# A change to a kernel

A Trainium2 kernel in raw Bass. Each change is traced through the code before it is run; then its result is given, and at the end why.

## The inputs

The reference program's inputs, by name, type and shape:

~~~text
L0_attn_x: float32 [4, 2048, 256]
L0_attn_norm_w: float32 [256]
L0_attn_norm_b: float32 [256]
L0_attn_in_proj_w: float32 [1024, 256]
L0_attn_conv_w_f: float32 [512, 1, 4]
L0_attn_conv_b_f: float32 [512]
L0_attn_x_proj_w_f: float32 [48, 512]
L0_attn_dt_proj_w_f: float32 [512, 16]
L0_attn_dt_proj_b_f: float32 [512]
L0_attn_A_log_f: float32 [512, 16]
L0_attn_D_f: float32 [512]
L0_attn_conv_w_r: float32 [512, 1, 4]
L0_attn_conv_b_r: float32 [512]
L0_attn_x_proj_w_r: float32 [48, 512]
L0_attn_dt_proj_w_r: float32 [512, 16]
L0_attn_dt_proj_b_r: float32 [512]
L0_attn_A_log_r: float32 [512, 16]
L0_attn_D_r: float32 [512]
L0_attn_out_proj_w: float32 [256, 512]
L0_ffn_attn_norm_w: float32 [256]
L0_ffn_ffn_norm_w: float32 [256]
L0_ffn_wq: float32 [256, 256]
L0_ffn_wk: float32 [64, 256]
L0_ffn_wv: float32 [64, 256]
L0_ffn_wo: float32 [256, 256]
L0_ffn_gate_w: float32 [8, 256]
L0_ffn_expert_w: float32 [8, 256, 256]
~~~

## The kernel

This version passes the check below. Parts that the changes do not touch are left out, as marked.

~~~python
import concourse.bass as bass
from concourse import mybir
from contextlib import ExitStack
F32 = mybir.dt.float32
BF16 = mybir.dt.bfloat16
ALU = mybir.AluOpType
ACT = mybir.ActivationFunctionType
AX = mybir.AxisListType
P = 128
C = 256
CK = C // P
CH = 512
# ... lines 13 to 17 left out
DI, DS, DTR = 512, 16, 16
DM = DI // P
TAPS = 4
HALO = TAPS - 1
WIN = CH + 2 * HALO
UNITS = DM * DS
class Phase:
# ... lines 25 to 28 left out
    def sb(self, name, shape, dtype=F32):
        return self.ctx.enter_context(self.nc.sbuf_tensor(f"{self.tag}_{name}", shape, dtype))
    def sem(self, name):
        self.sems.append(self.nc.alloc_semaphore(f"{self.tag}_{name}"))
        return self.sems[-1]
# ... lines 34 to 44 left out
def hold(eng, sem, value, passed):
    eng.wait_ge(sem, value)
    eng.sem_inc(passed, 1)
def rows(ap, i):
    return ap[bass.ds(i * CH, CH), :].rearrange("(t p) c -> p t c", p=P)
def cols(ap, i):
    return ap[:, bass.ds(i * CH, CH)].rearrange("(m p) t -> p m t", p=P)
def make_constants(nc, ident):
    with Phase(nc, "const") as ph:
        made = ph.sem("made")
# ... lines 55 to 63 left out
    NC = S // CH
# ... lines 65 to 67 left out
        sb, sem = ph.sb, ph.sem
        xs = sb("xs", [P, TT, C])
        tn = sb("tn", [P, TT, C])
        an = sb("an", [P, TT, C])
# ... lines 72 to 88 left out
        dve_passed, sp_passed = sem("dve_passed"), sem("sp_passed")
        t_ready, t_stored, a_ready = sem("t_ready"), sem("t_stored"), sem("a_ready")
        aT_ps, aT_sb, q_ps, k_ps, v_ps = sem("aT_ps"), sem("aT_sb"), sem("q_ps"), sem("k_ps"), sem("v_ps")
        high, rest, mid, low, v_ready = sem("high"), sem("rest"), sem("mid"), sem("low"), sem("v_ready")
        stored = sem("stored")
# ... lines 94 to 151 left out
                def split(i):
                    dve.wait_ge(q_ps, i + 1)
                    dve.wait_ge(high, 2 * i + 1)
                    nc.vector.tensor_tensor(qr[:, :, :], psum[:, 2:4, :], q3[:, 0, :, :], ALU.subtract).then_inc(rest, 1)
                    dve.wait_ge(high, 2 * i + 2)
                    nc.vector.tensor_tensor(kr[:, :], psum[0:KW, 4, :], k3[:, 0, :], ALU.subtract).then_inc(rest, 1)
                    dve.wait_ge(stored, STORES * i)
                    dve.wait_ge(mid, 2 * i + 1)
                    nc.vector.tensor_tensor(q3[:, 2, :, :], qr[:, :, :], q3[:, 1, :, :], ALU.subtract).then_inc(low, 1)
                    dve.wait_ge(mid, 2 * i + 2)
                    nc.vector.tensor_tensor(k3[:, 2, :], kr[:, :], k3[:, 1, :], ALU.subtract).then_inc(low, 1)
# ... lines 163 to 229 left out
def attention(nc, tag, psum, ident, qp, kp, v_in, ao, B, S):
    NT_Q = S // P
    NQB = S // CH
    N = B * KVH
    MROWS = REP * NT_Q
    NBUF = 3
# ... lines 236 to 244 left out
    NP = len(pieces)
    PB = 4
# ... lines 247 to 258 left out
    before = [0]
# ... lines 260 to 277 left out
    place = {use: n for n, use in enumerate(uses)}
# ... lines 279 to 292 left out
    with Phase(nc, tag) as ph:
        sb, sem = ph.sb, ph.sem
# ... lines 295 to 297 left out
        E = sb("e", [P, PB, REP, CH])
        O = sb("o", [P, CH])
        on = sb("on", [P, TT, REP, HD])
# ... lines 301 to 307 left out
        made, loaded = sem("made"), [sem(f"loaded{p}") for p in range(NBUF)]
        m_ps, m_red, n_max, mT_ps = sem("m_ps"), sem("m_red"), sem("n_max"), sem("mT_ps")
        m_high, m_rest, m_mid, m_low, m_in = sem("m_high"), sem("m_rest"), sem("m_mid"), sem("m_low"), sem("m_in")
        sp_passed, pool_passed, pe_passed = sem("sp_passed"), sem("pool_passed"), sem("pe_passed")
        s_ps, e_ready, masked, pv = sem("s_ps"), sem("e_ready"), sem("masked"), sem("pv")
        o_sb, oT_ps, recip, normed, stored = sem("o_sb"), sem("oT_ps"), sem("recip"), sem("normed"), sem("stored")
        BANK_O = 4
# ... lines 315 to 324 left out
                def load(it, par):
                    q, k, v = Q[par], K[par], V[par]
                    row = 0
                    for n in (3, 2, 1):
                        src = qp[bass.ds(it * REP, REP), 0:n, :, :]
                        sp.dma_start(q[row:row + n * HD, :, :], src.rearrange("h p d t -> (p d) h t")).then_inc(loaded[par], 16)
                        for r in range(n):
                            sp.dma_start(k[row + r * HD:row + (r + 1) * HD, :],
                                         kp[bass.ds(it, 1), 3 - n, :, :].rearrange("o d t -> (o d) t")).then_inc(loaded[par], 16)
                        row += n * HD
                    sp.dma_start(v[:, :, 0:HD], v_in[bass.ds(it, 1), :, :].rearrange("o (n p) d -> p (o n) d", p=P)
                                 ).then_inc(loaded[par], 16)
# ... lines 337 to 340 left out
                def store(it, qb):
                    b, g = it // KVH, it % KVH
                    sp.wait_ge(normed, it * NQB + qb + 1)
                    sp.dma_start(ao[bass.ds(b * S + qb * CH, CH), bass.ds(g * REP * HD, REP * HD)]
                                 .rearrange("(t p) c -> p t c", p=P),
                                 on[:, :, :, :].rearrange("p t h d -> p t (h d)")).then_inc(stored, 16)
# ... lines 347 to 547 left out
                def split(it):
                    dve.wait_ge(m_high, it + 1)
                    nc.vector.tensor_tensor(mr[:, :], psum[0:MROWS, turn_bank(("max", 0)), 0:P], m3[:, 0, :], ALU.subtract).then_inc(m_rest, 1)
                    dve.wait_ge(m_mid, it + 1)
                    nc.vector.tensor_tensor(m3[:, 2, :], mr[:, :], m3[:, 1, :], ALU.subtract).then_inc(m_low, 1)
# ... lines 553 to 581 left out
def ffn_out(nc, tag, psum, ident, ao, t_in, x, x_out, w_norm, woT, gateT, expT, n_chunks):
    NP = NE // 2
    GATE = 13
    ADDED0 = 6
    with Phase(nc, tag) as ph:
        sb, sem = ph.sb, ph.sem
# ... lines 588 to 598 left out
        lg, ex, sel = (sb(n, [P, TT, NE]) for n in ("lg", "ex", "sel"))
# ... lines 600 to 609 left out
        w_in, ones, masks, sp_passed = sem("w_in"), sem("ones"), sem("masks"), sem("sp_passed")
# ... lines 611 to 615 left out
        e_ps, added, r_ready, stored = sem("e_ps"), sem("added"), sem("r_ready"), sem("stored")
        BANK_A, BANK_O, BANK_L, BANKS_E = 0, 2, 2, (4, 5, 6, 7)
# ... lines 618 to 627 left out
                def load(i, par, first=False):
                    if not first:
                        hold(sp, aT_ps, i, sp_passed)
                        hold(sp, h_ready, 2 * i, sp_passed)
                    sp.dma_start(aos[:, :, :], rows(ao, i)).then_inc(at_in, 16)
                    sp.dma_start(ts[:, :, :], rows(t_in, i)).then_inc(at_in, 16)
                    if not first:
                        sp.wait_ge(r_ready, TT * (i - 1))
                    sp.dma_start(xs[par][:, :, :], rows(x, i)).then_inc(x_in[par], 16)
# ... lines 637 to 817 left out
def mamba_in(nc, tag, psum, ident, x, base, xp, zs, w_norm, b_norm, inT, B, S):
    NC = S // CH
    n_chunks = B * NC
    with Phase(nc, tag) as ph:
        sb, sem = ph.sb, ph.sem
        xs = sb("xs", [P, TT, C])
        sn = sb("sn", [P, TT, C])
        an = sb("an", [P, TT, C])
        bs = sb("bs", [P, TT, C])
# ... lines 827 to 836 left out
        dve_passed, sp_passed = sem("dve_passed"), sem("sp_passed")
        s_ready, a_ready, b_ready, b_stored = sem("s_ready"), sem("a_ready"), sem("b_ready"), sem("b_stored")
        aT_ps, aT_sb, x_ps, z_ps = sem("aT_ps"), sem("aT_sb"), sem("x_ps"), sem("z_ps")
        x_ready, z_ready, stored, zeroed = sem("x_ready"), sem("z_ready"), sem("stored"), sem("zeroed")
        with nc.Block() as block:
# ... lines 842 to 867 left out
            def _(dve):
                nc.vector.memset(zero[:, :, :], 0.0).then_inc(zeroed, 1)
                def norm(i):
# ... lines 871 to 891 left out
                    for t in range(TT):
                        dve.wait_ge(s_ready, TT * i + t + 1)
                        nc.vector.tensor_scalar(an[:, t, :], sn[:, t, :], rs[:, 1, t:t + 1], None,
                                                ALU.mult).then_inc(a_ready, 1)
                    dve.wait_ge(b_stored, 16 * i)
                    nc.vector.tensor_tensor(bs[:, :, :], xs[:, :, :], sn[:, :, :], ALU.add).then_inc(b_ready, 1)
                norm(0)
                def chunk(i, last):
                    if not last:
                        norm(i + 1)
                    dve.wait_ge(stored, 32 * i)
# ... lines 903 to 907 left out
            def _(pe):
                pe.wait_ge(w_in, 48)
                def chunk(i, last):
                    pe.wait_ge(aT_sb, CK * i)
                    for t in range(TT):
                        pe.wait_ge(a_ready, TT * i + t + 1)
                        for k in range(CK):
                            ins = nc.tensor.transpose(psum[:, k, t * P:(t + 1) * P], an[:, t, k * P:(k + 1) * P],
                                                      ident[:, :])
                    ins.then_inc(aT_ps, 1)
                    pe.wait_ge(aT_sb, CK * (i + 1))
                    for m in range(DM):
                        for half, bank, read, made in ((0, 2, x_ready, x_ps), (1, 4, z_ready, z_ps)):
                            if not (isinstance(i, int) and i == 0 and m < 2):
# ... lines 922 to 926 left out
                            ins.then_inc(made, 1)
# ... lines 928 to 934 left out
            def _(act):
# ... lines 936 to 940 left out
                def chunk(i, last):
                    act.wait_ge(aT_ps, i + 1)
                    act.wait_ge(z_ps, DM * i)
                    for k in range(CK):
                        nc.scalar.activation(aT[:, k, :], psum[:, k, :], ACT.Identity, scale=wn[:, k:k + 1],
                                             bias=bn[:, k:k + 1]).then_inc(aT_sb, 1)
                    if not last:
                        root(i + 1)
                    act.wait_ge(stored, 32 * i)
                    for m in range(DM):
                        act.wait_ge(z_ps, DM * i + m + 1)
                        nc.scalar.activation(zo[:, m, :], psum[:, 4 + m % 2, :], ACT.Silu).then_inc(z_ready, 1)
                root(0)
                looped(act, n_chunks, chunk)
def mamba_scan(nc, tag, psum, ident, reverse, xp, zs, y_other, y_out, conv_w, conv_b, xprojT, dtT, dt_b, a_log, d_w, B, S):
# ... lines 956 to 979 stand in the diff
        u = [sb(f"u{p}", [P, DM, CH]) for p in range(2)]
        dt = [sb(f"dt{p}", [P, DM, CH]) for p in range(2)]
        du = [sb(f"du{p}", [P, DM, CH]) for p in range(2)]
# ... lines 983 to 996 stand in the diff
        if reverse:
            yi = sb("yi", [P, DM, CH])
        cw, cb, tb, dw = sb("cw", [P, DM, TAPS]), sb("cb", [P, DM]), sb("tb", [P, DM]), sb("dw", [P, DM])
        cwd = sb("cwd", [P, DM, TAPS, P])
        dwd = sb("dwd", [P, DM, P])
# ... lines 1002 to 1022 stand in the diff
            if B > 1:
# ... lines 1024 to 1029 stand in the diff
                def load(i):
                    at = place(i)
                    sp.dma_start(win[:, :, :], xp[:, bass.ds(at // NC, 1), bass.ds((at % NC) * CH, WIN)]
                                 .rearrange("(m p) o t -> p m (o t)", p=P)).then_inc(win_in, 16)
# ... lines 1034 to 1062 stand in the diff
            def _(pool):
# ... lines 1064 to 1092 stand in the diff
            def _(pe):
# ... lines 1094 to 1182 stand in the diff
            def _(act):
                act.wait_ge(w_in, 112)
# ... lines 1185 to 1235 stand in the diff
                split(0, 0)
                middle(0, 0)
                for m in range(DM):
# ... lines 1239 to 1302 stand in the diff
                        ins = nc.vector.tensor_scalar(cwd[:, m, j, :], ident[:, :], cw[:, m, j:j + 1], None, ALU.mult)
                ins.then_inc(diags, 1)
                for m in range(DM):
                    ins = nc.vector.tensor_scalar(dwd[:, m, :], ident[:, :], dw[:, m:m + 1], None, ALU.mult)
# ... lines 1307 to 1370 stand in the diff
        ys = [sb(f"ys{p}", [P, DM, CH]) for p in range(2)]
        bs = [sb(f"bs{p}", [P, TT, C]) for p in range(2)]
        res = sb("res", [P, TT, C])
        wo = sb("wo", [P, DM, C])
        w_in, loaded = sem("w_in"), [sem("loaded_even"), sem("loaded_odd")]
        o_ps, added, stored = sem("o_ps"), sem("added"), sem("stored")
# ... lines 1377 to 1380 left out
        with nc.Block() as block:
            @block.sync
            def _(sp):
                def load(i, par, at):
                    sp.dma_start(ys[par][:, :, :], cols(y_in, at)).then_inc(loaded[par], 16)
                    sp.dma_start(bs[par][:, :, :], rows(base, at)).then_inc(loaded[par], 16)
                load(0, 0, 0)
                load(1, 1, 1)
                sp.dma_start(wo[:, :, :], outT.rearrange("(m p) n -> p m n", p=P)).then_inc(w_in, 16)
                def step(i, par):
                    sp.wait_ge(added, 2 * (i + 1))
                    sp.dma_start(rows(x_out, i), res[:, :, :]).then_inc(stored, 16)
                    load(i + 2, par, (i + 2) % n_chunks)
                phase_steps(sp, step)
                sp.wait_ge(stored, 16 * n_chunks)
# ... lines 1396 to 1411 left out
            def _(dve):
                def step(i, par):
                    dve.wait_ge(stored, 16 * i)
                    dve.wait_ge(loaded[par], 32 * (i // 2 + 1))
                    for n in range(2):
                        dve.wait_ge(o_ps, 2 * i + n + 1)
                        nc.vector.tensor_tensor(res[:, 2 * n:2 * n + 2, :],
                                                psum[:, 2 * par + n, :].rearrange("p (t c) -> p t c", t=2),
                                                bs[par][:, 2 * n:2 * n + 2, :], ALU.add).then_inc(added, 1)
                phase_steps(dve, step)
def macaron_block(nc, x, out, f, m, B, S):
    NT, N = B * S, B * S // CH
    scratch = lambda name, shape, dtype=F32: nc.dram_tensor(name, shape, dtype, kind="Internal").ap()
# ... lines 1425 to 1430 left out
    base = scratch("base", (NT, C))
    xp = scratch("xp", (DI, B, S + 2 * HALO))
    zs, y, yz = (scratch(n, (DI, NT)) for n in ("zs", "y", "yz"))
    with ExitStack() as ctx:
        psum = ctx.enter_context(nc.psum_tensor("psum", [P, 8, CH], F32))
        ident = ctx.enter_context(nc.sbuf_tensor("ident", [P, P], F32))
# ... lines 1437 to 1443 left out
        for tag, reverse, other, to in (("f", False, None, y), ("r", True, y, yz)):
# ... lines 1445 to 1448 left out
def kernel(**inputs):
# ... lines 1450 to 1453 left out
    B, S, _ = a["L0_attn_x"].shape
# ... lines 1455 to 1457 left out
    data = {"x": np.ascontiguousarray(a["L0_attn_x"].reshape(B * S, C))}
# ... lines 1459 to 1472 left out
    for part, arrays in (("", data), ("f_", ffn), ("m_", mamba)):
        aps[part] = {k: nc.dram_tensor(f"in_{part}{k}", w.shape, mybir.dt.from_np(w.dtype), kind="ExternalInput").ap()
# ... lines 1475 to 1480 left out
~~~

## The check

Each version is built for the chip and then run in the instruction-level simulator with its race detector on. The run must end, and the outputs must be finite and agree with the reference within bounds. A version can fail by a data race, a semaphore race, a deadlock, NaN or inf, wrong values, a read of memory that it has not written, or a refusal by the build. The simulator fills memory that was never written with NaN and refuses most reads of bytes that still belong to an earlier tile. The race detector takes semaphore waits and drains, with what follows from them, as order. Queue order serves between TensorE's matmuls and transposes, except in the row-tile case below; on another engine it does not order a compute instruction's write after an earlier compute instruction's read, whatever the distance. It also counts as data races, when nothing orders them, two engines on one PSUM bank and 32-partition quadrant, reads included; two matmuls from different row tiles of one tiling mode into one bank and quadrant; and two Pool instructions in which different Q7 cores both read or both write the same 16 partitions, the cores being counted from each operand's start partition. A wait on an engine's compute instruction covers its earlier compute instructions. Most reads of SBUF or PSUM bytes last written under another tensor's name are refused, padding included.

## Change 1, to the kernel above

~~~diff
--- before.py
+++ after.py
@@ -956,24 +956,24 @@
     NC = S // CH
     N = B * NC
     BC = 2 * DS
-    SEG = CH + 1
-    NH, CB = 4, 4
-    POOL_N = ()
-    assert NC % 2 == 0 and DS % NH == DS % CB == 0 and len(POOL_N) % 2 == 0 and all(n >= 3 for n in POOL_N)
+    UNIT = [(n, m) for n in range(DS) for m in range(DM)]
+    NH, NCS = 4, 8
+    POOL_N = (3, 6, 9, 12, 15)
     DVE_N = [n for n in range(DS) if n not in POOL_N]
-    data = slice(0, CH) if reverse else slice(1, SEG)
-    SEED = CH if reverse else 0
-    LAST = 0 if reverse else CH
+    assert NC % 2 == 0 and DS % NH == DS % NCS == 0 and all(n >= 3 for n in POOL_N)
+    LAST = 0 if reverse else CH - 1
     flip = slice(None, None, -1) if reverse else slice(None)
-    X0 = 4
-    row_bank = lambda n: 6 + n % 2
-    TAP_SLOTS, S_SILU, S_X, S_DT, S_EXP, S_DU = 7, 8, 9, 10, 12, 13
-    tap_slot = [z * TAP_SLOTS // (TAPS * DM) for z in range(TAPS * DM)]
-    def db_place(n):
-        return 2 if n in POOL_N else DVE_N.index(n) % 2
+    BANK_A, BANK_B, BANK_X = 4, 6, 7
+    PE_DT, PE_CONV, PE_X = 2, 7, 14
+    A_SPLIT, A_MID, A_SOFT, A_EXP, A_LN, A_CONV, A_SILU = 0, 1, 4, 9, 10, 9, 13
+    V_REST, V_LOW = 0, 1
+    G_ADD, G_DU = 10, 11
     def b_count(i, n):
         made = POOL_N if n in POOL_N else DVE_N
         return len(made) * i + sum(z <= n for z in made)
+    def b_turn(par, n):
+        made = POOL_N if n in POOL_N else DVE_N
+        return (par * (len(made) % 2) + made.index(n)) % 2
     with Phase(nc, tag) as ph:
         sb, sem = ph.sb, ph.sem
         win = sb("win", [P, DM, WIN])
@@ -983,14 +983,13 @@
         sp1 = sb("sp1", [P, DM, CH])
         bc = [sb(f"bc{p}", [3 * BC, CH], BF16) for p in range(2)]
         mid0 = sb("mid0", [BC, CH], BF16)
-        rest = sb("rest", [BC, CH])
         xd = sb("xd", [BC + DTR, CH])
-        sel = sb("sel", [3 * BC, BC, P], BF16)
-        db = [sb(f"db{p}", [P, DM, SEG]) for p in range(3 if POOL_N else 2)]
-        dec = [sb(f"dec{p}", [P, DM, SEG]) for p in range(2)]
-        h = [sb(f"h{p}", [P, DM, SEG]) for p in range(NH)]
-        cs = sb("cs", [P, CB, CH])
-        bs = sb("bs", [P, CH]) if POOL_N else None
+        sel = sb("sel", [3 * BC, DS, P], BF16)
+        db = [sb(f"db{p}", [P, DM, CH]) for p in range(2)]
+        dbp = sb("dbp", [P, DM, CH])
+        h = [sb(f"h{p}", [P, DM, CH]) for p in range(NH)]
+        cs = sb("cs", [P, NCS, CH])
+        bs = [sb(f"bs{p}", [P, CH]) for p in range(2)]
         state = sb("state", [P, DS, DM])
         zeros = sb("zeros", [P, DM])
         yo = sb("yo", [P, DM, CH])
@@ -1002,21 +1001,21 @@
         al, an = sb("al", [P, DM, DS]), sb("an", [P, DM, DS])
         wx = sb("wx", [P, DM, BC + DTR])
         wt = sb("wt", [BC + DTR, DI])
+        bcd = [nc.dram_tensor(f"{tag}_bcd{p}", (BC, CH), F32, kind="Internal").ap() for p in range(2)]
         sp_passed = sem("sp_passed")
         w_in, made, a_exp, a_neg, diags = sem("w_in"), sem("made"), sem("a_exp"), sem("a_neg"), sem("diags")
         cleared, win_in, cv_ps, cv_sb, u_ready = sem("cleared"), sem("win_in"), sem("cv_ps"), sem("cv_sb"), sem("u_ready")
         xp_ps, xd_sb, bc_high, bc_rest, bc_mid, bc_low = (sem(n) for n in ("xp_ps", "xd_sb", "bc_high", "bc_rest", "bc_mid", "bc_low"))
-        mid0_sb = sem("mid0_sb")
+        bc_out, c_in, b_in = sem("bc_out"), sem("c_in"), [sem("b_in_even"), sem("b_in_odd")]
         dt_ps, dt_read, logs, dt_ready, du_ready = sem("dt_ps"), sem("dt_read"), sem("logs"), sem("dt_ready"), sem("du_ready")
-        b_ps, c_ps, b_sb, c_sb, decay = sem("b_ps"), sem("c_ps"), sem("b_sb"), sem("c_sb"), sem("decay")
-        dve_b, pool_b, seeded = sem("dve_b"), sem("pool_b"), sem("seeded")
+        b_ps, decay = sem("b_ps"), sem("decay")
+        dve_b, pool_b = sem("dve_b"), sem("pool_b")
         scanned, carried, hc_ready, summed = sem("scanned"), sem("carried"), sem("hc_ready"), sem("summed")
         y_done, y_read, stored = sem("y_done"), sem("y_read"), sem("stored")
         y_in, z_in, y_added = sem("y_in"), sem("z_in"), sem("y_added")
-        CLEARED = 2 + 2
-        HC0 = CB
+        NP = len(POOL_N)
         def place(i):
-            return (2 * N - 1 - i) % N if reverse else i % N
+            return (4 * N - 1 - i) % N if reverse else i % N
         def in_steps(eng, step):
             for r in range(NC):
                 step(r, r % 2, r == 0, r == 0, r == NC - 1)
@@ -1024,6 +1023,8 @@
                 with eng.Fori(0, B - 1) as b:
                     for r in range(NC):
                         step(b * NC + NC + r, r % 2, False, r == 0, r == NC - 1)
+        def chunk_of(i, par, n):
+            return (i, par, n) if n < DS else (i + 1, 1 - par, n - DS)
         with nc.Block() as block:
             @block.sync
             def _(sp):
@@ -1034,29 +1035,58 @@
                 def store(i):
                     hold(sp, y_read, DM * (i + 1), sp_passed)
                     sp.dma_start(cols(y_out, place(i)), yo[:, :, :]).then_inc(stored, 16)
-                def load_z(i):
-                    sp.dma_start(yo[:, :, :], cols(zs, place(i))).then_inc(z_in, 16)
+                def store_bc(i, par):
+                    hold(sp, xd_sb, i + 1, sp_passed)
+                    sp.dma_start(bcd[par], xd[0:BC, :]).then_inc(bc_out, 16)
+                def row_c(i, par, n):
+                    if n == 0:
+                        hold(sp, bc_out, 16 * (i + 1), sp_passed)
+                    sp.dma_start(cs[:, n % NCS, :], bcd[par][DS + n:DS + n + 1, :].to_broadcast([P, CH])).then_inc(c_in, 16)
+                def row_b(i, par, j):
+                    sp.dma_start(bs[(par * (NP % 2) + j) % 2][:, :], bcd[par][POOL_N[j]:POOL_N[j] + 1, :].to_broadcast([P, CH])
+                                 ).then_inc(b_in[(par * (NP % 2) + j) % 2], 16)
                 load(0)
                 for dst, src in ((cw[:, :, :], conv_w), (cb[:, :], conv_b), (tb[:, :], dt_b), (dw[:, :], d_w), (al[:, :, :], a_log),
                                  (wx[:, :, :], xprojT.rearrange("(m p) n -> p m n", p=P)), (wt[BC:BC + DTR, :], dtT)):
                     sp.dma_start(dst, src).then_inc(w_in, 16)
                 if reverse:
                     sp.dma_start(yi[:, :, :], cols(y_other, place(0))).then_inc(y_in, 16)
+                sp.wait_ge(cv_ps, DM)
+                load(1)
+                store_bc(0, 0)
+                for n in range(NCS):
+                    row_c(0, 0, n)
+                for j in range(2):
+                    row_b(0, 0, j)
                 def step(i, par, first, opens, ends):
-                    hold(sp, cv_ps, DM * (i + 1), sp_passed)
-                    load(i + 1)
-                    if not first:
-                        store(i - 1)
-                    if reverse:
-                        if not first:
-                            hold(sp, stored, 16 * i, sp_passed)
-                        load_z(i)
-                        hold(sp, y_added, DM * (i + 1), sp_passed)
-                        sp.dma_start(yi[:, :, :], cols(y_other, place(i + 1))).then_inc(y_in, 16)
+                    for n in range(DS):
+                        if n == 0:
+                            hold(sp, cv_ps, DM * (i + 2), sp_passed)
+                            load(i + 2)
+                        if n == 1:
+                            store_bc(i + 1, 1 - par)
+                        if n == 3 and not first:
+                            store(i - 1)
+                        if n == 5 and reverse:
+                            if not first:
+                                hold(sp, stored, 16 * i, sp_passed)
+                            sp.dma_start(yo[:, :, :], cols(zs, place(i))).then_inc(z_in, 16)
+                            hold(sp, y_added, DM * (i + 1), sp_passed)
+                            sp.dma_start(yi[:, :, :], cols(y_other, place(i + 1))).then_inc(y_in, 16)
+                        hold(sp, hc_ready, DS * i + n + 1, sp_passed)
+                        row_c(*chunk_of(i, par, n + NCS))
+                        if n in POOL_N:
+                            hold(sp, pool_b, b_count(i, n), sp_passed)
+                            j = POOL_N.index(n) + 2
+                            row_b(*((i, par, j) if j < NP else (i + 1, 1 - par, j - NP)))
                 in_steps(sp, step)
                 store(N - 1)
                 sp.wait_ge(stored, 16 * N)
-                sp.wait_ge(win_in, 16 * (N + 1))
+                sp.wait_ge(win_in, 16 * (N + 2))
+                sp.wait_ge(bc_out, 16 * (N + 1))
+                sp.wait_ge(c_in, 16 * (DS * N + NCS))
+                for p in range(2):
+                    sp.wait_ge(b_in[p], 16 * len(range(p, NP * N + 2, 2)))
                 if reverse:
                     sp.wait_ge(y_in, 16 * (N + 1))
             @block.gpsimd
@@ -1064,29 +1094,34 @@
                 pool.wait_ge(made, 1)
                 for part in range(3):
                     nc.gpsimd.affine_select(out=sel[:, :, :], in_=sel[:, :, :], compare_op=ALU.not_equal, fill=1.0,
-                                            base=-part * BC, pattern=[[-1, BC], [0, P]], channel_multiplier=1).then_inc(made, 1)
+                                            base=-part * BC, pattern=[[-1, DS], [0, P]], channel_multiplier=1).then_inc(made, 1)
                     pool.wait_ge(made, part + 2)
-                pool.sem_inc(hc_ready, HC0)
+                def softplus(i, par):
+                    pool.wait_ge(logs, 2 * (i + 1))
+                    nc.gpsimd.tensor_tensor(dt[par][:, :, :], sp1[:, :, :], dt[par][:, :, :], ALU.add).then_inc(dt_ready, 1)
                 def times_u(i, par):
                     pool.wait_ge(dt_ready, i + 1)
                     pool.wait_ge(u_ready, i + 1)
                     nc.gpsimd.tensor_tensor(du[par][:, :, :], dt[par][:, :, :], u[par][:, :, :], ALU.mult).then_inc(du_ready, 1)
                 def times_b(i, par, n):
-                    pool.wait_ge(b_sb, b_count(i, n))
-                    pool.wait_ge(scanned, DS * i + n - 3)
-                    nc.gpsimd.tensor_tensor(db[2][:, :, data], du[par][:, :, :], bs[:, :].unsqueeze(1).to_broadcast([P, DM, CH]),
+                    turn, j = b_turn(par, n), POOL_N.index(n)
+                    pool.wait_ge(b_in[turn], 16 * ((NP * i + j) // 2 + 1))
+                    pool.wait_ge(du_ready, i + 1)
+                    nc.gpsimd.tensor_tensor(dbp[:, :, :], du[par][:, :, :], bs[turn][:, :].unsqueeze(1).to_broadcast([P, DM, CH]),
                                             ALU.mult).then_inc(pool_b, 1)
+                softplus(0, 0)
                 times_u(0, 0)
                 def step(i, par, first, opens, ends):
                     for n in range(DS):
                         pool.wait_ge(carried, DS * i + n + 1)
-                        pool.wait_ge(c_sb, DS * i + n + 1)
-                        hb = h[n % NH][:, :, data]
-                        nc.gpsimd.tensor_tensor(hb, hb, cs[:, n % CB, :].unsqueeze(1).to_broadcast([P, DM, CH]), ALU.mult
-                                                ).then_inc(hc_ready, 1)
+                        pool.wait_ge(c_in, 16 * (DS * i + n + 1))
+                        nc.gpsimd.tensor_tensor(h[n % NH][:, :, :], h[n % NH][:, :, :],
+                                                cs[:, n % NCS, :].unsqueeze(1).to_broadcast([P, DM, CH]), ALU.mult).then_inc(hc_ready, 1)
                         if n + 3 in POOL_N:
                             times_b(i, par, n + 3)
-                        if n == S_DU:
+                        if n == G_ADD:
+                            softplus(i + 1, 1 - par)
+                        if n == G_DU:
                             times_u(i + 1, 1 - par)
                 in_steps(pool, step)
             @block.tensor
@@ -1094,89 +1129,85 @@
                 pe.wait_ge(w_in, 112)
                 pe.wait_ge(made, 4)
                 pe.wait_ge(diags, 2)
-                def conv(i, par, z):
-                    m, j = z // TAPS, z % TAPS
-                    if z == 0:
+                def conv(i, m):
+                    if m == 0:
                         pe.wait_ge(win_in, 16 * (i + 1))
-                        pe.wait_ge(dt_read, 2 * DM * i)
-                    if j == 0 and m >= 2:
-                        pe.wait_ge(cv_sb, DM * i + m - 1)
-                    off = 2 * HALO - j if reverse else j
-                    ins = nc.tensor.matmul(psum[:, X0 + m % 2, :], cwd[:, m, j, :], win[:, m, off:off + CH],
-                                           start=j == 0, stop=j == TAPS - 1)
-                    if j == TAPS - 1:
-                        ins.then_inc(cv_ps, 1)
+                        pe.wait_ge(dt_read, 2 * DM * i if not isinstance(i, int) or i > 0 else 0)
+                    else:
+                        pe.wait_ge(cv_sb, DM * i + m)
+                    for j in range(TAPS):
+                        off = 2 * HALO - j if reverse else j
+                        ins = nc.tensor.matmul(psum[:, BANK_X, :], cwd[:, m, j, :], win[:, m, off:off + CH],
+                                               start=j == 0, stop=j == TAPS - 1)
+                    ins.then_inc(cv_ps, 1)
                 def x_proj(i, par):
                     pe.wait_ge(u_ready, i + 1)
                     for m in range(DM):
-                        ins = nc.tensor.matmul(psum[0:BC + DTR, X0, :], wx[:, m, :], u[par][:, m, :],
+                        ins = nc.tensor.matmul(psum[0:BC + DTR, BANK_X, :], wx[:, m, :], u[par][:, m, :],
                                                start=m == 0, stop=m == DM - 1)
                     ins.then_inc(xp_ps, 1)
                 def dt_proj(i, m):
-                    pe.wait_ge(xd_sb, i + 1)
-                    if m >= 2:
-                        pe.wait_ge(dt_read, 2 * (DM * i + m - 1))
-                    nc.tensor.matmul(psum[:, X0 + m % 2, :], wt[BC:BC + DTR, m * P:(m + 1) * P], xd[BC:BC + DTR, :],
+                    if m == 0:
+                        pe.wait_ge(bc_mid, 2 * (i + 1))
+                        pe.wait_ge(bc_low, i + 1)
+                    else:
+                        pe.wait_ge(dt_read, 2 * (DM * i + m))
+                    nc.tensor.matmul(psum[:, BANK_X, :], wt[BC:BC + DTR, m * P:(m + 1) * P], xd[BC:BC + DTR, :],
                                      start=True, stop=True, tile_position=(BC, 0)).then_inc(dt_ps, 1)
-                def row_c(i, par, n):
+                def row_b(i, par, n):
                     if n == 0:
                         pe.wait_ge(bc_high, i + 1)
-                        pe.wait_ge(bc_mid, i + 1)
+                        pe.wait_ge(bc_mid, 2 * (i + 1))
                         pe.wait_ge(bc_low, i + 1)
-                    nc.tensor.matmul(psum[:, row_bank(n), :], sel[:, DS + n, :], bc[par][:, :], start=True, stop=True).then_inc(c_ps, 1)
-                def row_b(i, par, n):
-                    pe.wait_ge(c_sb, DS * i + n + 1)
-                    nc.tensor.matmul(psum[:, row_bank(n), :], sel[:, n, :], bc[par][:, :], start=True, stop=True).then_inc(b_ps, 1)
-                def row_is_free(i, n):
-                    pe.wait_ge(b_sb if n in POOL_N else dve_b, b_count(i, n))
-                def skip(i, first):
+                    nc.tensor.matmul(psum[:, BANK_B, :], sel[:, n, :], bc[par][:, :], start=True, stop=True).then_inc(b_ps, 1)
+                def next_row_b(i, par, n):
+                    pe.wait_ge(dve_b, b_count(i, n))
+                    after = n + 1
+                    while after % DS in POOL_N:
+                        after += 1
+                    row_b(*chunk_of(i, par, after))
+                def skip(i, par, first):
                     for m in range(DM):
                         if not first:
                             pe.wait_ge(y_read, DM * (i - 1) + m + 1)
-                        nc.tensor.matmul(psum[:, m, :], dwd[:, m, :], u[i_par[0]][:, m, :], start=True, stop=False)
+                        nc.tensor.matmul(psum[:, m, :], dwd[:, m, :], u[par][:, m, :], start=True, stop=False)
                     if reverse:
                         pe.wait_ge(y_in, 16 * (i + 1))
                         for m in range(DM):
                             nc.tensor.matmul(psum[:, m, :], ident[:, :], yi[:, m, :], start=False, stop=False).then_inc(y_added, 1)
                 def sum_state(i, n):
-                    pe.wait_ge(hc_ready, HC0 + DS * i + n + 1)
+                    pe.wait_ge(hc_ready, DS * i + n + 1)
                     for m in range(DM):
-                        ins = nc.tensor.matmul(psum[:, m, :], ident[:, :], h[n % NH][:, m, data], start=False, stop=n == DS - 1)
+                        ins = nc.tensor.matmul(psum[:, m, :], ident[:, :], h[n % NH][:, m, :], start=False, stop=n == DS - 1)
                         if n == DS - 1:
                             ins.then_inc(y_done, 1)
                     pe.sem_inc(summed, 1)
-                i_par = [0]
-                for z in range(TAPS * DM):
-                    conv(0, 0, z)
+                for m in range(DM):
+                    conv(0, m)
                 x_proj(0, 0)
                 for m in range(DM):
                     dt_proj(0, m)
-                row_c(0, 0, 0)
                 row_b(0, 0, 0)
-                row_c(0, 0, 1)
-                row_b(0, 0, 1)
+                for m in range(DM):
+                    conv(1, m)
+                x_proj(1, 1)
+                next_row_b(0, 0, 0)
                 def step(i, par, first, opens, ends):
-                    i_par[0] = par
-                    def later(n):
-                        return (i, par, n) if n < DS else (i + 1, 1 - par, n - DS)
-                    def earlier(n):
-                        return (i, n) if n >= 0 else (i - 1, n + DS)
                     for n in range(DS):
-                        for z in range(TAPS * DM):
-                            if tap_slot[z] == n:
-                                conv(i + 1, 1 - par, z)
-                        if n == S_X:
-                            x_proj(i + 1, 1 - par)
-                        for m in range(DM):
-                            if n == S_DT + m // 2:
-                                dt_proj(i + 1, m)
-                        row_is_free(i, n)
-                        row_c(*later(n + 2))
-                        row_b(*later(n + 2))
+                        if (n + 1) % DS not in POOL_N:
+                            next_row_b(*chunk_of(i, par, n + 1))
                         if n == 1:
-                            skip(i, first)
-                        if n or not first:
-                            sum_state(*earlier(n - 1))
+                            skip(i, par, first)
+                        if n:
+                            sum_state(i, n - 1)
+                        elif not first:
+                            sum_state(i - 1, DS - 1)
+                        if PE_DT <= n < PE_DT + DM:
+                            dt_proj(i + 1, n - PE_DT)
+                        if PE_CONV <= n < PE_CONV + DM:
+                            conv(i + 2, n - PE_CONV)
+                        if n == PE_X:
+                            x_proj(i + 2, par)
                 in_steps(pe, step)
                 sum_state(N - 1, DS - 1)
             @block.scalar
@@ -1185,51 +1216,39 @@
                 nc.scalar.activation(an[:, :, :], al[:, :, :], ACT.Exp).then_inc(a_exp, 1)
                 def conv_out(i, par, m):
                     act.wait_ge(cv_ps, DM * i + m + 1)
-                    nc.scalar.activation(u[par][:, m, :], psum[:, X0 + m % 2, :], ACT.Identity, bias=cb[:, m:m + 1]).then_inc(cv_sb, 1)
+                    nc.scalar.activation(u[par][:, m, :], psum[:, BANK_X, :], ACT.Identity, bias=cb[:, m:m + 1]).then_inc(cv_sb, 1)
                 def silu(i, par):
                     act.wait_ge(cv_sb, DM * (i + 1))
                     nc.scalar.activation(u[par][:, :, :], u[par][:, :, :], ACT.Silu).then_inc(u_ready, 1)
                 def split(i, par):
                     act.wait_ge(xp_ps, i + 1)
-                    act.wait_ge(bc_rest, i)
-                    nc.scalar.activation(xd[:, :], psum[0:BC + DTR, X0, :], ACT.Copy).then_inc(xd_sb, 1)
-                    act.wait_ge(xd_sb, i + 1)
-                    nc.scalar.activation(bc[par][0:BC, :], xd[0:BC, :], ACT.Copy).then_inc(bc_high, 1)
+                    act.wait_ge(bc_out, 16 * i)
+                    nc.scalar.activation(xd[:, :], psum[0:BC + DTR, BANK_X, :], ACT.Copy).then_inc(xd_sb, 1)
+                    nc.scalar.activation(bc[par][0:BC, :], psum[0:BC, BANK_X, :], ACT.Copy).then_inc(bc_high, 1)
                 def middle(i, par):
                     act.wait_ge(bc_rest, i + 1)
-                    nc.scalar.activation(bc[par][BC:2 * BC, :], rest[:, :], ACT.Copy).then_inc(bc_mid, 1)
+                    nc.scalar.activation(mid0[:, :], psum[0:BC, BANK_X, :], ACT.Copy).then_inc(bc_mid, 1)
+                    nc.scalar.activation(bc[par][BC:2 * BC, :], psum[0:BC, BANK_X, :], ACT.Copy).then_inc(bc_mid, 1)
                 def softplus_in(i, par, m):
                     act.wait_ge(dt_ps, DM * i + m + 1)
                     if m == 0:
                         act.wait_ge(dt_ready, i)
-                    nc.scalar.activation(sp1[:, m, :], psum[:, X0 + m % 2, :], ACT.Abs, bias=tb[:, m:m + 1]).then_inc(dt_read, 1)
-                    nc.scalar.activation(dt[par][:, m, :], psum[:, X0 + m % 2, :], ACT.Relu, bias=tb[:, m:m + 1]).then_inc(dt_read, 1)
+                    nc.scalar.activation(sp1[:, m, :], psum[:, BANK_X, :], ACT.Abs, bias=tb[:, m:m + 1]).then_inc(dt_read, 1)
+                    nc.scalar.activation(dt[par][:, m, :], psum[:, BANK_X, :], ACT.Relu, bias=tb[:, m:m + 1]).then_inc(dt_read, 1)
                 def softplus_exp(i):
                     act.wait_ge(dt_read, 2 * DM * (i + 1))
                     nc.scalar.activation(sp1[:, :, :], sp1[:, :, :], ACT.Exp, scale=-1.0).then_inc(logs, 1)
                 def softplus_ln(i):
                     act.wait_ge(logs, 2 * i + 1)
                     nc.scalar.activation(sp1[:, :, :], sp1[:, :, :], ACT.Ln, bias=1.0).then_inc(logs, 1)
-                def copy_c(i, n):
-                    act.wait_ge(c_ps, DS * i + n + 1)
-                    act.wait_ge(hc_ready, HC0 + DS * i + n - CB + 1)
-                    nc.scalar.activation(cs[:, n % CB, :], psum[:, row_bank(n), :], ACT.Copy).then_inc(c_sb, 1)
-                def copy_b(i, n):
-                    act.wait_ge(b_ps, DS * i + n + 1)
-                    act.wait_ge(pool_b, b_count(i, n) - 1)
-                    nc.scalar.activation(bs[:, :], psum[:, row_bank(n), :], ACT.Copy).then_inc(b_sb, 1)
-                def decays(i, par, n):
-                    if n == 0:
-                        act.wait_ge(dt_ready, i + 1)
-                    for m in range(DM):
-                        ins = nc.scalar.activation(dec[n % 2][:, m, data], dt[par][:, m, :], ACT.Exp, scale=an[:, m, n:n + 1])
-                    ins.then_inc(decay, 1)
-                def seed(i, n):
-                    act.wait_ge(carried, DS * (i - 1) + n + 1)
-                    nc.scalar.activation(db[db_place(n)][:, :, SEED], state[:, n, :], ACT.Copy).then_inc(seeded, 1)
                 def carry(n, ends):
                     kept = zeros[:, :] if ends else h[n % NH][:, :, LAST]
                     nc.scalar.activation(state[:, n, :], kept, ACT.Copy).then_inc(carried, 1)
+                def read_y(i, m):
+                    act.wait_ge(y_done, DM * i + m + 1)
+                    if m == 0:
+                        act.wait_ge(stored, 16 * i)
+                    nc.scalar.activation(yo[:, m, :], psum[:, m, :], ACT.Copy).then_inc(y_read, 1)
                 for m in range(DM):
                     conv_out(0, 0, m)
                 silu(0, 0)
@@ -1239,64 +1258,51 @@
                     softplus_in(0, 0, m)
                 softplus_exp(0)
                 softplus_ln(0)
-                copy_c(0, 0)
-                copy_c(0, 1)
+                for m in range(DM):
+                    conv_out(1, 1, m)
+                silu(1, 1)
                 act.wait_ge(a_neg, 1)
-                act.wait_ge(cleared, CLEARED)
-                nc.scalar.activation(db[db_place(0)][:, :, SEED], state[:, 0, :], ACT.Copy).then_inc(seeded, 1)
-                decays(0, 0, 0)
+                act.wait_ge(cleared, 2)
                 def step(i, par, first, opens, ends):
-                    def later(n):
-                        return (i, par, n) if n < DS else (i + 1, 1 - par, n - DS)
-                    for n in range(DS):
-                        if n or not first:
-                            act.wait_ge(scanned, DS * i + n)
+                    for k, (n, m) in enumerate(UNIT):
+                        if k >= 2 or not first:
+                            act.wait_ge(scanned, UNITS * i + k - 1)
+                        if k == 0:
+                            act.wait_ge(dt_ready, i + 1)
+                        if m == 1 and (n or not first):
+                            act.wait_ge(scanned, UNITS * i + DM * n)
                             carry((n - 1) % DS, ends if n else opens)
-                        i1, par1, n1 = later(n + 1)
-                        if n + 1 < DS and first:
-                            nc.scalar.activation(db[db_place(n1)][:, :, SEED], state[:, n1, :], ACT.Copy).then_inc(seeded, 1)
-                        else:
-                            seed(i1, n1)
-                        decays(i1, par1, n1)
-                        i2, par2, n2 = later(n + 2)
-                        copy_c(i2, n2)
-                        if n2 in POOL_N:
-                            copy_b(i2, n2)
+                        nc.scalar.activation(psum[:, BANK_A + k % 2, :], dt[par][:, m, :], ACT.Exp, scale=an[:, m, n:n + 1]
+                                             ).then_inc(decay, 1)
                         if not reverse and n == 1 and not first:
-                            read_y(i - 1)
-                        for m in range(DM):
-                            if n == tap_slot[m * TAPS + TAPS - 1] + 1:
-                                conv_out(i + 1, 1 - par, m)
-                        if n == S_SILU:
-                            silu(i + 1, 1 - par)
-                        if n == S_X:
+                            read_y(i - 1, m)
+                        if m != 1:
+                            continue
+                        if n == A_SPLIT:
                             split(i + 1, 1 - par)
-                        if n == S_X + 1:
+                        if n == A_MID:
                             middle(i + 1, 1 - par)
-                        for m in range(DM):
-                            if n == S_DT + m // 2:
-                                softplus_in(i + 1, 1 - par, m)
-                        if n == S_EXP:
+                        if A_SOFT <= n < A_SOFT + DM:
+                            softplus_in(i + 1, 1 - par, n - A_SOFT)
+                        if n == A_EXP:
                             softplus_exp(i + 1)
+                        if n == A_LN:
                             softplus_ln(i + 1)
-                def read_y(i):
-                    for m in range(DM):
-                        act.wait_ge(y_done, DM * i + m + 1)
-                        if m == 0:
-                            act.wait_ge(stored, 16 * i)
-                        nc.scalar.activation(yo[:, m, :], psum[:, m, :], ACT.Copy).then_inc(y_read, 1)
+                        if A_CONV <= n < A_CONV + DM:
+                            conv_out(i + 2, par, n - A_CONV)
+                        if n == A_SILU:
+                            silu(i + 2, par)
                 in_steps(act, step)
-                act.wait_ge(scanned, DS * N)
+                act.wait_ge(scanned, UNITS * N)
                 carry(DS - 1, True)
                 if not reverse:
-                    read_y(N - 1)
+                    for m in range(DM):
+                        read_y(N - 1, m)
             @block.vector
             def _(dve):
                 nc.vector.memset(sel[:, :, :], 0.0).then_inc(made, 1)
                 nc.vector.memset(state[:, :, :], 0.0).then_inc(cleared, 1)
                 nc.vector.memset(zeros[:, :], 0.0).then_inc(cleared, 1)
-                for p in range(2):
-                    nc.vector.memset(dec[p][:, :, SEED], 0.0).then_inc(cleared, 1)
                 dve.wait_ge(w_in, 112)
                 for m in range(DM):
                     for j in range(TAPS):
@@ -1307,64 +1313,54 @@
                 ins.then_inc(diags, 1)
                 dve.wait_ge(a_exp, 1)
                 nc.vector.tensor_scalar(an[:, :, :], an[:, :, :], -1.0, None, ALU.mult).then_inc(a_neg, 1)
-                def split(i, par):
+                dve.wait_ge(cleared, 2)
+                def split_rest(i, par):
+                    dve.wait_ge(xd_sb, i + 1)
                     dve.wait_ge(bc_high, i + 1)
-                    dve.wait_ge(bc_mid, i)
-                    nc.vector.tensor_tensor(rest[:, :], xd[0:BC, :], bc[par][0:BC, :], ALU.subtract).then_inc(bc_rest, 1)
-                    dve.wait_ge(bc_rest, i + 1)
-                    nc.vector.tensor_copy(mid0[:, :], rest[:, :]).then_inc(mid0_sb, 1)
-                    dve.wait_ge(mid0_sb, i + 1)
-                    nc.vector.tensor_tensor(bc[par][2 * BC:3 * BC, :], rest[:, :], mid0[:, :], ALU.subtract).then_inc(bc_low, 1)
-                def softplus(i, par):
-                    dve.wait_ge(logs, 2 * (i + 1))
-                    nc.vector.tensor_tensor(dt[par][:, :, :], sp1[:, :, :], dt[par][:, :, :], ALU.add).then_inc(dt_ready, 1)
+                    nc.vector.tensor_tensor(psum[0:BC, BANK_X, :], psum[0:BC, BANK_X, :], bc[par][0:BC, :], ALU.subtract).then_inc(bc_rest, 1)
+                def split_low(i, par):
+                    dve.wait_ge(bc_mid, 2 * (i + 1))
+                    nc.vector.tensor_tensor(bc[par][2 * BC:3 * BC, :], psum[0:BC, BANK_X, :], mid0[:, :], ALU.subtract).then_inc(bc_low, 1)
                 def times_b(i, par, n):
-                    if n in POOL_N:
-                        return
-                    dve.wait_ge(b_ps, DS * i + n + 1)
+                    dve.wait_ge(b_ps, b_count(i, n))
                     if n == 0:
                         dve.wait_ge(du_ready, i + 1)
-                    nc.vector.tensor_tensor(db[db_place(n)][:, :, data], du[par][:, :, :],
-                                            psum[:, row_bank(n), :].unsqueeze(1).to_broadcast([P, DM, CH]), ALU.mult).then_inc(dve_b, 1)
-                def read_y(i):
-                    dve.wait_ge(z_in, 16 * (i + 1))
-                    for m in range(DM):
-                        dve.wait_ge(y_done, DM * i + m + 1)
-                        nc.vector.tensor_tensor(yo[:, m, :], psum[:, m, :], yo[:, m, :], ALU.mult).then_inc(y_read, 1)
-                split(0, 0)
-                softplus(0, 0)
+                    nc.vector.tensor_tensor(db[b_turn(par, n)][:, :, :], du[par][:, :, :],
+                                            psum[:, BANK_B, :].unsqueeze(1).to_broadcast([P, DM, CH]), ALU.mult).then_inc(dve_b, 1)
+                def read_y(i, m):
+                    if m == 0:
+                        dve.wait_ge(z_in, 16 * (i + 1))
+                    dve.wait_ge(y_done, DM * i + m + 1)
+                    nc.vector.tensor_tensor(yo[:, m, :], psum[:, m, :], yo[:, m, :], ALU.mult).then_inc(y_read, 1)
+                split_rest(0, 0)
+                split_low(0, 0)
                 times_b(0, 0, 0)
                 def step(i, par, first, opens, ends):
-                    def later(n):
-                        return (i, par, n) if n < DS else (i + 1, 1 - par, n - DS)
-                    for n in range(DS):
-                        i1, par1, n1 = later(n + 1)
-                        if n:
-                            dve.wait_ge(scanned, DS * i + n)
-                        elif not first:
-                            dve.wait_ge(scanned, DS * i)
-                        times_b(i1, par1, n1)
+                    for k, (n, m) in enumerate(UNIT):
+                        if m == 0:
+                            if (n + 1) % DS not in POOL_N:
+                                if k or not first:
+                                    dve.wait_ge(scanned, UNITS * i + k)
+                                times_b(*chunk_of(i, par, n + 1))
+                            if not first:
+                                dve.wait_ge(carried, DS * (i - 1) + n + 1)
+                            if n >= NH or not first:
+                                dve.wait_ge(summed, DS * i + n - NH + 1)
+                            dve.wait_ge(pool_b if n in POOL_N else dve_b, b_count(i, n))
+                        made_b = dbp if n in POOL_N else db[b_turn(par, n)]
+                        dve.wait_ge(decay, UNITS * i + k + 1)
+                        nc.vector.tensor_tensor_scan(h[n % NH][:, m, flip], psum[:, BANK_A + k % 2, flip], made_b[:, m, flip],
+                                                     state[:, n, m:m + 1], ALU.mult, ALU.add).then_inc(scanned, 1)
                         if reverse and n == 1 and not first:
-                            read_y(i - 1)
-                        dve.wait_ge(decay, DS * i + n + 1)
-                        dve.wait_ge(seeded, DS * i + n + 1)
-                        if n in POOL_N:
-                            dve.wait_ge(pool_b, b_count(i, n))
-                        else:
-                            dve.wait_ge(dve_b, b_count(i, n))
-                        if n >= NH or not first:
-                            dve.wait_ge(summed, DS * i + n - NH + 1)
-                        nc.vector.tensor_tensor_scan(h[n % NH][:, :, :].rearrange("p m t -> p (m t)")[:, flip],
-                                                     dec[n % 2][:, :, :].rearrange("p m t -> p (m t)")[:, flip],
-                                                     db[db_place(n)][:, :, :].rearrange("p m t -> p (m t)")[:, flip],
-                                                     0.0, ALU.mult, ALU.add).then_inc(scanned, 1)
-                        if n == S_X:
-                            split(i + 1, 1 - par)
-                        if n == S_EXP:
-                            softplus(i + 1, 1 - par)
+                            read_y(i - 1, m)
+                        if m == 3 and n == V_REST:
+                            split_rest(i + 1, 1 - par)
+                        if m == 3 and n == V_LOW:
+                            split_low(i + 1, 1 - par)
                 in_steps(dve, step)
                 if reverse:
-                    read_y(N - 1)
+                    for m in range(DM):
+                        read_y(N - 1, m)
 def mamba_out(nc, tag, psum, y_in, base, x_out, outT, n_chunks):
     with Phase(nc, tag) as ph:
         sb, sem = ph.sb, ph.sem
~~~

### Trace

1. Hunks in order.
 - Constants: units become (n, m) pairs, 64 per chunk. `POOL_N = (3, 6, 9, 12, 15)`, `NCS = 8`, and BANK_A is 4 and 5, BANK_B 6, BANK_X 7.
 - Buffers: `rest` and `dec` go. `db`, `h` lose the seed column, `dbp`, two `bs` and DRAM `bcd` arrive, `cs` has 8 slots, `sel` has 16 rows.
 - Semaphores: `bc_out`, `c_in`, `b_in[2]` arrive; `seeded`, `b_sb`, `c_sb`, `c_ps`, `mid0_sb` go.
 - SP: stores B/C rows to DRAM and broadcasts them back.
 - Pool: takes softplus and times_b from `bs`.
 - PE: conv runs two chunks ahead, one bank for B rows.
 - ACT: decays go to PSUM, and the split reads PSUM.
 - DVE: 64 scans per chunk, and the split works in BANK_X.

2. Space and legality. Large items per partition: u, dt, du 48 KiB; sp1 8; win 8.1; db 16; dbp 8; h 32; cs 16; bs 4; yo and yi 16; cwd 8; dwd 2; sel 4; bc, mid0, xd, wt and wx about 8. That is near 180 KiB, far below 208. PSUM banks used are 0 to 7. `split_rest`, `split_low`, `times_b` and each scan have one PSUM input, and every PSUM write is fp32. No Pool operand is in PSUM.

3. Do decays collide with scans? ACT writes bank 4 + k % 2 after `act.wait_ge(scanned, UNITS * i + k - 1)`. At k=2 of chunk 0 that is 1, so scan 0 has released bank 4. At i=1, k=0 it is 63, and scan 62 used bank 4. Middle trip i=0, k=30 waits for 29. DVE waits `decay` k+1. The banks are kept apart.

4. BANK_X turnover. x_proj(i+1) ends with `xp_ps`; ACT reads it twice; DVE waits `xd_sb` and `bc_high`, then subtracts in place; ACT waits `bc_rest`, writes mid0 and middle; DVE waits `bc_mid` 2(i+2); dt_proj m=0 waits `bc_mid` and `bc_low`. Later dt_proj wait `dt_read` 2(4(i+1)+m). conv(i+2,0) waits `dt_read` 8(i+2), each later m waits `cv_sb`, and x_proj waits `u_ready`, which follows all four cv_sb. In the preamble conv(1,0) waits 8, which softplus_in(0,0..3) supplies. Bank 7 has one user at a time. The row tile of dt_proj is also separated from its neighbours by these waits.

5. Is u[par] overwritten too early? conv_out(i+2) writes it at n=9..12 of step i. The PE issues skip(i) at n=1 and conv(i+2) from n=7, so the `cv_ps` wait covers skip and x_proj(i). times_u(i) precedes `du_ready`, which DVE took before the scans ACT has waited for. u[par] is free by then.

6. db and dbp. Eleven DVE rows, so the turn is (par + index) % 2. times_b(n+1) waits scanned 64i + 4n, covering scans through n-1; the same-turn row is two DVE rows back, at most n-1. Pool writes dbp for n+3 after `carried` 16i+n+1, and ACT increments that only after all scans of n. The previous dbp row is n or earlier (at n=0, row 15 of chunk i-1). Both are closed.

7. State and h. Scan n waits `carried` 16(i-1)+n+1 and `summed` 16i+n-3. At i=0, n=4 the latter is 1, sent once sum_state(0,0) is issued; its reads of h are covered by the `b_ps` wait in times_b, since the matmul of row 5 comes later on the PE. carry reads h before Pool overwrites it, since Pool waits `carried`. At the last trip the carry of 15 follows `scanned` 64N. The order holds.

8. Row B sequence on the PE. Preamble issues rows 0 and 1, the second after dve_b 1. At n=0 `next_row_b` of row 1 waits dve_b 2 and issues row 2; at n=1 row 2 leads to 4. At n=13 row 14 leads past 15 to row 0 of chunk i+1. At n=15 the wait is 11(i+1)+1, met by DVE's times_b at k=60. No cycle appears, and b_ps counts match `b_count`.

9. SP progress and DRAM reuse. At step i: n=0 waits cv_ps 4(i+2), produced a step earlier; n=1 waits xd_sb i+2, from ACT's n=0; n=8 waits bc_out 16(i+2). ACT's split(i+1) waits bc_out 16(i+1), already stored. bcd[1-par] is rewritten after SP has seen hc_ready 16i+1 and pool_b for row 15 of chunk i-1. Reads of the old rows appear consumed, provided c_in really proves their arrival. In reverse, z loads at n=5 after `stored` 16i. No deadlock.

10. Row B arrivals: rows j=0 and j=1 are both in flight, but on b_in[0] and b_in[1]. `row_b` j+2 goes out only after `pool_b` of row j. Pool's target is 16((5i+j)//2+1). Chunk 0: j=0 → 16 on sem 0, j=1 → 16 on sem 1, j=2 → 32 on sem 0. Each semaphore has one DMA outstanding, so each value has one meaning. At the end `len(range(p, NP * N + 2, 2))` matches.

11. Row C arrivals. The preamble runs `for n in range(NCS): row_c(0, 0, n)`: eight DMAs, each `.then_inc(c_in, 16)`, with no wait between their issues after the one bc_out hold. All eight are in flight on one semaphore. Pool then runs `pool.wait_ge(c_in, 16 * (DS * i + n + 1))`: 16 for n=0, 32 for n=1. Could 16 be reached without all of row 0? The Trainium skill's page on DMA says each of the up to 16 engines posts its own +1 and they finish independently, that completion is not FIFO per issuing engine, and that with two DMAs in flight on one semaphore the later one's early completions can fill the count. So 16 may be 15 from row 0 plus 1 from row 1.

12. Does another wait close it? Pool's other wait at n=0 is `carried`, which comes from ACT and DVE and says nothing of cs. SP's hold on `hc_ready` comes after the Pool read. In steady state, row n+8 is issued once hc_ready reaches 16i+n+1, while several of rows n+1..n+7 may still be outstanding. Only the last `sp.wait_ge(c_in, 16 * (DS * N + NCS))` waits for a full total. At n=0 nothing selects row 0's own increments.

13. The same weak wait leaves the read of cs[:, 0, :] without a proven write, so stale data or a data race is the consequence. The fault itself is that different increments can meet the wait. Other one-semaphore DMA streams differ: win_in, bc_out, y_in and z_in have one DMA outstanding, and w_in 112 waits for all seven.

14. Weighing. Banks, buffers, counts and progress close. The c_in wait stands open at Pool's first multiply, on every schedule that has rows in flight together, and no printed line before it separates the increments. The forecast is a semaphore race on `c_in`, ahead of the data race on cs that follows from it. What remains in doubt is whether the detector treats DMAs of one queue as finishing in order.

Verdict before the run: it fails with a semaphore race (chance of passing: 30 in 100).

### Result

The version failed with a semaphore race.

~~~text
SemaphoreRace: Pool (I-14414) waits for semaphore $118 scan_f_c_in >= 16, which can be met by SP (I-13511) (incremented it to 16) and also by SP (I-13518) (incremented it to 128): on hardware the wait may pass after either.
~~~

## Trying a fix

Step 11 found this. In the message, Pool's first wait, `scan_f_c_in` >= 16, can be met by SP's I-13511 (row 0, to 16) or I-13518, which reached 128 = 16 * 8 as the preamble's eighth row. Each `cs` slot needs its own semaphore and count.

~~~diff
--- before.py
+++ after.py
@@ -1007,5 +1007,5 @@
         cleared, win_in, cv_ps, cv_sb, u_ready = sem("cleared"), sem("win_in"), sem("cv_ps"), sem("cv_sb"), sem("u_ready")
         xp_ps, xd_sb, bc_high, bc_rest, bc_mid, bc_low = (sem(n) for n in ("xp_ps", "xd_sb", "bc_high", "bc_rest", "bc_mid", "bc_low"))
-        bc_out, c_in, b_in = sem("bc_out"), sem("c_in"), [sem("b_in_even"), sem("b_in_odd")]
+        bc_out, c_in, b_in = sem("bc_out"), [sem(f"c_in{p}") for p in range(NCS)], [sem("b_in_even"), sem("b_in_odd")]
         dt_ps, dt_read, logs, dt_ready, du_ready = sem("dt_ps"), sem("dt_read"), sem("logs"), sem("dt_ready"), sem("du_ready")
         b_ps, decay = sem("b_ps"), sem("decay")
@@ -1042,5 +1042,5 @@
                     if n == 0:
                         hold(sp, bc_out, 16 * (i + 1), sp_passed)
-                    sp.dma_start(cs[:, n % NCS, :], bcd[par][DS + n:DS + n + 1, :].to_broadcast([P, CH])).then_inc(c_in, 16)
+                    sp.dma_start(cs[:, n % NCS, :], bcd[par][DS + n:DS + n + 1, :].to_broadcast([P, CH])).then_inc(c_in[n % NCS], 16)
                 def row_b(i, par, j):
                     sp.dma_start(bs[(par * (NP % 2) + j) % 2][:, :], bcd[par][POOL_N[j]:POOL_N[j] + 1, :].to_broadcast([P, CH])
@@ -1085,5 +1085,6 @@
                 sp.wait_ge(win_in, 16 * (N + 2))
                 sp.wait_ge(bc_out, 16 * (N + 1))
-                sp.wait_ge(c_in, 16 * (DS * N + NCS))
+                for p in range(NCS):
+                    sp.wait_ge(c_in[p], 16 * (DS // NCS * N + 1))
                 for p in range(2):
                     sp.wait_ge(b_in[p], 16 * len(range(p, NP * N + 2, 2)))
@@ -1115,5 +1116,5 @@
                     for n in range(DS):
                         pool.wait_ge(carried, DS * i + n + 1)
-                        pool.wait_ge(c_in, 16 * (DS * i + n + 1))
+                        pool.wait_ge(c_in[n % NCS], 16 * (DS // NCS * i + n // NCS + 1))
                         nc.gpsimd.tensor_tensor(h[n % NH][:, :, :], h[n % NH][:, :, :],
                                                 cs[:, n % NCS, :].unsqueeze(1).to_broadcast([P, DM, CH]), ALU.mult).then_inc(hc_ready, 1)
~~~

Row n + 8 reuses the semaphore of row n and is issued only after `hc_ready` for row n, which follows Pool's wait on it, so one DMA is outstanding per semaphore. Each slot gets two rows per chunk plus the preamble's, 2N + 1 in all, as the final waits ask. Seven more semaphores are needed, likely within the limit. The main risk is a second fault in this large rewrite, but the bank, buffer and DRAM orders recount as closed. Chance of passing: 80 in 100.

The patched version passed the check.

The run confirms the per-slot semaphores, their counts and the room for seven more; the patched version was not run on a chip. The patch cures the fault and gives up nothing of the change: eight rows may still be in flight. "Needs its own semaphore" is too strong: a wait for each row before the next is issued would also separate the increments, at the cost of that overlap. `b_in` already keeps one DMA per semaphore.

## Why change 1 failed

A wait for a count is sound only if no increment other than those it counts can meet it: one that it does not count must come after the wait, or after those it counts. The Trainium skill's DMA page supplies the reason: engines finish independently. Before the change, ACT filled `cs` with `copy_c`, one `c_sb` increment per instruction on one engine, so the count named the row. A chip could read stale parts of `cs` (not run).

The trace in hindsight. The forecast was right. Steps 11 and 12 decided it, and they hold: the first finds that the count does not identify row 0, the second that no other wait at n=0 selects it. Step 14's doubt is settled: in judging this wait, the detector does not take DMAs of one queue as finishing in order. The data race on `cs` in step 13 was not reported in this run. In the patched version the per-slot waits close it, and with it step 9's proviso about arrival.

To carry over. When a change prefetches several DMAs ahead, count how many can be in flight on each semaphore. If a wait asks for fewer than all of them, check that every increment it does not count is ordered after the wait or after the increments it counts. A semaphore for each slot, with one DMA outstanding on it, is one way to get that.
